# Moving the final layer-norm row scaling of all but the last batch element from VectorE to GpSimd, with a hand-back semaphore for the statistics buffers

A Trainium2 kernel in raw Bass, reviewed for correctness before it was run.

## The reference

~~~python
import numpy as np
import jax
import jax.numpy as jnp
def _softmax(x, axis=-1):
    return jax.nn.softmax(x, axis=axis)
def _gelu(x):
    return jax.nn.gelu(x, approximate=True)
def _silu(x):
    return jax.nn.silu(x)
def _sigmoid(x):
    return jax.nn.sigmoid(x)
def _layernorm(x, axis=-1, eps=1e-05):
    m = jnp.mean(x, axis=axis, keepdims=True)
    v = jnp.var(x, axis=axis, keepdims=True)
    return (x - m) / jnp.sqrt(v + eps)
def _scatter_add(tgt, idx, src, axis=0):
    return tgt.at[idx].add(src)
def _segment_sum(src, seg, n):
    return jax.ops.segment_sum(src, seg, n)
kernel_name = 'mk_adj_resnorm_d2_adj_r2_282e44'
def setup_inputs(seed: int=0):
    np.random.seed(seed)
    _w = jnp.asarray
    def _rec_inputs():
        import jax
        import jax.numpy as jnp
        _gk = jax.random.key(seed)
        x = -0.0002928 + 1 * jax.random.normal(jax.random.fold_in(_gk, 1), (8, 1024, 128), jnp.float32)
        _a = jax.random.bernoulli(jax.random.fold_in(_gk, 2), 0.00390625, (1024, 1024))
        _a = jnp.logical_or(_a, jnp.swapaxes(_a, -1, -2))
        _a = jnp.logical_or(_a, jnp.eye(1024, dtype=bool))
        _af = _a.astype(jnp.float32)
        _af = _af * jax.random.uniform(jax.random.fold_in(_gk, 3), (1024, 1024), jnp.float32, 0.05, 1)
        adj = _af
        return (x, adj)
    x, adj = _rec_inputs()
    def _L0_gnn_setup():
        import jax, jax.numpy as jnp
        import numpy as np
        N = 2048
        NFEAT, NHID, NCLASS = (128, 256, 128)
        B = 4
        def _slconv(x, adj, S, W):
            support = jnp.einsum('bnf,fh->bnh', x, W)
            weighting = adj * S
            return jnp.einsum('nm,bmh->bnh', weighting, support)
        key = jax.random.key(seed)
        ks = jax.random.split(key, 6)
        x = jax.random.normal(ks[0], (B, N, NFEAT), dtype=jnp.float32)
        adj = jax.random.uniform(ks[1], (N, N), dtype=jnp.float32)
        S = jnp.ones((N, N), dtype=jnp.float32)
        W1 = jax.random.normal(ks[2], (NFEAT, NHID), dtype=jnp.float32) / np.sqrt(NFEAT)
        W2 = jax.random.normal(ks[3], (NHID, 2 * NHID), dtype=jnp.float32) / np.sqrt(NHID)
        W3 = jax.random.normal(ks[4], (2 * NHID, NCLASS), dtype=jnp.float32) / np.sqrt(2 * NHID)
        return {'x': x, 'adj': adj, 'S': S, 'W1': W1, 'W2': W2, 'W3': W3}
    _L0_gnn_all = _L0_gnn_setup()
    _L0_gnn_in = {k: v for k, v in _L0_gnn_all.items() if k in ('W1', 'W2', 'W3')}
    del _L0_gnn_all
    def _L1_gnn_setup():
        import jax, jax.numpy as jnp
        import numpy as np
        B, T, D, H = (64, 1024, 128, 128)
        MAX_SKIP = 4
        def _lstm_last(Wih, Whh, bih, bhh, xs):
            N, _, Hd = xs.shape
            bias = bih + bhh
            def step(carry, x_t):
                h, c = carry
                g = x_t @ Wih.T + h @ Whh.T + bias
                i, f, gg, o = jnp.split(g, 4, axis=-1)
                c = jax.nn.sigmoid(f) * c + jax.nn.sigmoid(i) * jnp.tanh(gg)
                h = jax.nn.sigmoid(o) * jnp.tanh(c)
                return ((h, c), None)
            init = (jnp.zeros((N, Hd), xs.dtype), jnp.zeros((N, Hd), xs.dtype))
            (h_last, _), _ = jax.lax.scan(step, init, jnp.swapaxes(xs, 0, 1))
            return h_last
        key = jax.random.key(seed)
        ks = jax.random.split(key, 8)
        s = 0.05
        x = jax.random.normal(ks[0], (B, T, D), jnp.float32)
        adj = jax.random.uniform(ks[1], (T, T), jnp.float32) / T
        Wg0 = jax.random.normal(ks[2], (D, H), jnp.float32) * s
        bg0 = jnp.zeros((H,), jnp.float32)
        Wg1 = jax.random.normal(ks[3], (H, H), jnp.float32) * s
        bg1 = jnp.zeros((H,), jnp.float32)
        Wih = jax.random.normal(ks[4], (MAX_SKIP, 4 * H, H), jnp.float32) * s
        Whh = jax.random.normal(ks[5], (MAX_SKIP, 4 * H, H), jnp.float32) * s
        bih = jax.random.normal(ks[6], (MAX_SKIP, 4 * H), jnp.float32) * s
        bhh = jax.random.normal(ks[7], (MAX_SKIP, 4 * H), jnp.float32) * s
        return dict(x=x, adj=adj, Wg0=Wg0, bg0=bg0, Wg1=Wg1, bg1=bg1, Wih=Wih, Whh=Whh, bih=bih, bhh=bhh)
    _L1_gnn_all = _L1_gnn_setup()
    _L1_gnn_in = {k: v for k, v in _L1_gnn_all.items() if k in ('Wg0', 'bg0', 'Wg1', 'bg1', 'Wih', 'Whh', 'bih', 'bhh')}
    del _L1_gnn_all
    return {'x': x, 'adj': adj, 'L0_gnn_W1': _L0_gnn_in['W1'], 'L0_gnn_W2': _L0_gnn_in['W2'], 'L0_gnn_W3': _L0_gnn_in['W3'], 'L1_gnn_Wg0': _L1_gnn_in['Wg0'], 'L1_gnn_bg0': _L1_gnn_in['bg0'], 'L1_gnn_Wg1': _L1_gnn_in['Wg1'], 'L1_gnn_bg1': _L1_gnn_in['bg1'], 'L1_gnn_Wih': _L1_gnn_in['Wih'], 'L1_gnn_Whh': _L1_gnn_in['Whh'], 'L1_gnn_bih': _L1_gnn_in['bih'], 'L1_gnn_bhh': _L1_gnn_in['bhh']}
def reference(x, adj, L0_gnn_W1, L0_gnn_W2, L0_gnn_W3, L1_gnn_Wg0, L1_gnn_bg0, L1_gnn_Wg1, L1_gnn_bg1, L1_gnn_Wih, L1_gnn_Whh, L1_gnn_bih, L1_gnn_bhh):
    import jax
    import jax.numpy as jnp
    def _L0_gnn_ref(x, adj, S, W1, W2, W3):
        import jax, jax.numpy as jnp
        import numpy as np
        N = 2048
        NFEAT, NHID, NCLASS = (128, 256, 128)
        B = 4
        def _slconv(x, adj, S, W):
            support = jnp.einsum('bnf,fh->bnh', x, W)
            weighting = adj * S
            return jnp.einsum('nm,bmh->bnh', weighting, support)
        h = jax.nn.relu(_slconv(x, adj, S, W1))
        h = jax.nn.relu(_slconv(h, adj, S, W2))
        return _slconv(h, adj, S, W3)
    def _L1_gnn_ref(x, adj, Wg0, bg0, Wg1, bg1, Wih, Whh, bih, bhh):
        import jax, jax.numpy as jnp
        import numpy as np
        B, T, D, H = (64, 1024, 128, 128)
        MAX_SKIP = 4
        def _lstm_last(Wih, Whh, bih, bhh, xs):
            N, _, Hd = xs.shape
            bias = bih + bhh
            def step(carry, x_t):
                h, c = carry
                g = x_t @ Wih.T + h @ Whh.T + bias
                i, f, gg, o = jnp.split(g, 4, axis=-1)
                c = jax.nn.sigmoid(f) * c + jax.nn.sigmoid(i) * jnp.tanh(gg)
                h = jax.nn.sigmoid(o) * jnp.tanh(c)
                return ((h, c), None)
            init = (jnp.zeros((N, Hd), xs.dtype), jnp.zeros((N, Hd), xs.dtype))
            (h_last, _), _ = jax.lax.scan(step, init, jnp.swapaxes(xs, 0, 1))
            return h_last
        h = jax.nn.relu(jnp.einsum('ts,bsh->bth', adj, x @ Wg0 + bg0))
        h = jax.nn.relu(jnp.einsum('ts,bsh->bth', adj, h @ Wg1 + bg1))
        Bv, Tv, Hd = h.shape
        for p in range(1, MAX_SKIP + 1):
            nw = Tv // p
            wins = h[:, :nw * p, :].reshape(Bv * nw, p, Hd)
            last = _lstm_last(Wih[p - 1], Whh[p - 1], bih[p - 1], bhh[p - 1], wins)
            idx = jnp.arange(nw) * p + (p - 1)
            h = h.at[:, idx, :].set(last.reshape(Bv, nw, Hd))
        return h
    x = _layernorm(x + _L0_gnn_ref(x, adj, adj, L0_gnn_W1, L0_gnn_W2, L0_gnn_W3), axis=-1)
    x = _layernorm(x + _L1_gnn_ref(x, adj, L1_gnn_Wg0, L1_gnn_bg0, L1_gnn_Wg1, L1_gnn_bg1, L1_gnn_Wih, L1_gnn_Whh, L1_gnn_bih, L1_gnn_bhh), axis=-1)
    return x
_drawn_inputs = setup_inputs
def setup_inputs(seed=0):
    import zlib
    import numpy as np
    out = dict(_drawn_inputs(seed))
    spreads = {'L1_gnn_bg0': (0.0, 0.1), 'L1_gnn_bg1': (0.0, 0.487)}
    factors = {'L1_gnn_Whh': 8.0, 'L1_gnn_bih': 3.003, 'L1_gnn_bhh': 3.059}
    for name, (base, spread) in spreads.items():
        noise = np.random.default_rng([zlib.crc32(name.encode()), seed]).standard_normal(out[name].shape)
        drawn = base * np.exp(spread * noise) if base else spread * noise
        out[name] = jnp.asarray(drawn.astype(out[name].dtype))
    for name, factor in factors.items():
        out[name] = (out[name] * factor).astype(out[name].dtype)
    return out
~~~

## The kernel before

This version passed the check below.

Parts that the change does not touch are left out, as marked.

~~~python
from collections import namedtuple
from contextlib import ExitStack
import numpy as np
import concourse.bass as bass
import concourse.mybir as mybir
F32 = mybir.dt.float32
F32R = mybir.dt.float32r
I32 = mybir.dt.int32
ALU = mybir.AluOpType
ACT = mybir.ActivationFunctionType
P = 128
BANK = 512
BANKS = 8
HI, LO = 0, 1
EPS = 1e-5
NEWTON = 3
LN_STEPS = 2 + 3 + 3 * NEWTON
SKIPS = 4
GI, GF, GG, GO = range(4)
BLOCKS, RUNS = 4, 12
RUN, PITCH = 86, 88
PER_BLOCK = RUNS // BLOCKS
OPEN_BLOCK = PER_BLOCK * RUN
def node_order(n):
    return np.arange(n).reshape(n // BLOCKS, BLOCKS).T.reshape(n)
def build(nc, x, adj_t, w1, w2, w3, wg0, bg0, wg1, bg1, wih_t, whh_t, bih, bhh, out):
    B, N, F = x.shape
    H1, H2 = w1.shape[1], w2.shape[1]
    MT = N // P
    HALVES = N // BANK
    K2, K3 = H1 // P, H2 // P
    PAIRS = B // 2
# ... lines 33 to 35 left out
    with ctx:
        base = (nc.sbuf_base + 63) // 64 * 64
        top = [base]
        def place(nbytes):
            at = top[0]
            top[0] += (nbytes + 63) // 64 * 64
            return at
        def sb(name, shape, dt, at=None):
            size = 4 * int(np.prod(shape[1:]))
            return nc.alloc_sbuf_tensor_at(name, shape, dt, offset=place(size) if at is None else at)
        KB = 1024
        adj_at = place(2 * MT * N * 4)
        adj = sb("adj", [P, 2, MT, N], F32R, adj_at)
        square = sb("square", [P, MT, N], F32, adj_at + MT * N * 4)
        xb_at = place(4 * B * N)
        xb = sb("xb", [P, B, MT, F], F32, xb_at)
        node = sb("node", [P, 2, N], F32R)
        big_at = place(32 * KB)
# ... lines 54 to 74 left out
        WIDE, NARROW = BANK + 2, 4 * RUN
# ... lines 76 to 88 left out
        lstm_end[0] = adj_at
        ht_last = lstm("ht_last", [P, 2, N], F32R)
        hw_last = lstm("hw_last", [P, 2, RUNS * PITCH], F32R)
        hfull_last = lstm("hfull_last", [P, BLOCKS * OPEN_BLOCK], F32)
        hfull_late = lstm("hfull_late", [P, BLOCKS * OPEN_BLOCK], F32)
        gates_last = lstm("gates_last", [P, 5, WIDE], F32)
        hstep_last = lstm("hstep_last", [P, 2, BANK], F32R)
        assert lstm_end[0] <= adj_at + 2 * MT * N * 4
        hw_late = sb("hw_late", [P, 2, RUNS * PITCH], F32R, xb_at)
        OUT_BEFORE_LATE = 4
        assert 4 * 2 * RUNS * PITCH <= 3 * 4 * N
        wg_raw_at = place(2 * KB)
        wg_raw = sb("wg_raw", [P, 4, F], F32, wg_raw_at)
        wgs = sb("wgs", [P, 2, 2, F], F32R)
        cross_at = place(2 * KB)
        cross = sb("cross", [P, 2, 2, F], F32, cross_at)
        bparts = sb("bparts", [P, 2, 2, F], F32R, cross_at)
        bias0 = [sb("bias0_a", [P, BANK], F32, cross_at), sb("bias0_b", [P, BANK], F32, wg_raw_at)]
        brow = sb("brow", [P, 2, F], F32R)
        ident_f = sb("ident_f", [P, P], F32)
        ones = sb("ones", [P, P], F32R)
        lb_raw = sb("lb_raw", [P, 2, SKIPS * 4], F32)
        lb = sb("lb", [P, SKIPS * 4], F32)
        sel = sb("sel", [P, 4], F32)
        s3full = sb("s3full", [P, 2, F], F32)
        stats = sb("stats", [P, 16, 6], F32)
        mv = sb("mv", [P, 16, 2], F32)
        took_wait = sb("took_wait", [P, 2], F32)
        newton = sb("newton", [P, 3, 16], F32)
        assert top[0] <= nc.sbuf_usable_end
        ps = ctx.enter_context(nc.psum_tensor("ps", [P, BANKS, BANK], F32))
        def sem(name):
            return ctx.enter_context(nc.semaphore(name))
        x0_in = sem("x0_in")
        xr_in = sem("xr_in")
        adj_in = [sem(f"adj_in{m}") for m in range(MT)]
        w1_in = sem("w1_in")
        w0_in = sem("w0_in")
        lw_in = sem("lw_in")
        eye_set = sem("eye_set")
        const_set = sem("const_set")
        own = sem("own")
        ln_step = sem("ln_step")
        cell_step = sem("cell_step")
        sq_done = sem("sq_done")
        sq_act = sem("sq_act")
        adj_used = sem("adj_used")
        a_mm, a_hi, a_lo = sem("a_mm"), sem("a_hi"), sem("a_lo")
        a_ln = sem("a_ln")
        b_mm, b_hi, b_lo = sem("b_mm"), sem("b_hi"), sem("b_lo")
        acc_step = sem("acc_step")
        acc_hi, acc_lo = sem("acc_hi"), sem("acc_lo")
        sum_mm, sum_hi, sum_lo = sem("sum_mm"), sem("sum_hi"), sem("sum_lo")
        bias_mm, bias_set = sem("bias_mm"), sem("bias_set")
        bias_add = sem("bias_add")
        lw_hi, lw_lo = sem("lw_hi"), sem("lw_lo")
        gate_mm = sem("gate_mm")
        gate_act = sem("gate_act")
        cell_done = sem("cell_done")
        tanh_done = sem("tanh_done")
        h_done = sem("h_done")
        runs_set = sem("runs_set")
        fin_mm = sem("fin_mm")
        fin_add = sem("fin_add")
        shift_set = sem("shift_set")
        out_ready = sem("out_ready")
        half_ready = sem("half_ready")
        out_done = sem("out_done")
        A1, P1, A2, P2, P3, A3 = HALVES, MT * H1 // BANK, HALVES * K2, HALVES * K3, MT // 2, MT // 2
        A_MM = A1 + P1 + A2 + P2 + P3
        A_LO = A_MM + 1
        A_MM_PAIR, A_LO_PAIR = 2 * A_MM + A3, 2 * A_LO + A3
        A_HI_PAIR = 2 * A_LO
        A_PRE = 1 + MT + 2
        W1_AT = 5
        assert A_MM_PAIR % BANKS == 0
        def a_lo_of(q):
            if q < 0:
                return a_lo_of(q + A_MM_PAIR) - A_LO_PAIR
            if q >= 2 * A_MM:
                return 2 * A_LO + (q - 2 * A_MM) + 1
            j, r = divmod(q, A_MM)
            return j * A_LO + r + 1 + (r >= A1 + P1 + A2)
        LW = 2 * SKIPS - 1
        B_PRE = MT
        ADDED = 7
        B_MM = 8
        GB = 6
        def splits(slot):
            return slot < B - 1
        def b_lo_of(slot, r):
            return r + 1 + (r >= 6 and splits(slot))
        Step = namedtuple("Step", "stream p s w0 n back held")
        WINDOWS = {1: BANK, 2: N // 2, 3: 4 * RUN, 4: 3 * RUN}
        X, Y, Z = 0, 1, 2
        def step(stream, p, s, w0=0, back=None, held=False):
            return Step(stream, p, s, w0, WINDOWS[p], (2 if stream == X else 1) if back is None else back, held)
        def finished_by(item, begun):
            begun.append(item)
# ... lines 188 to 190 left out
        SLOT = [step(Y, 1, 0), ("stats", 3), ("adj_x", 0, 0, 8), ("ahead",), step(X, 3, 0),
# ... lines 192 to 197 left out
        DRAIN = [("adj_x", 0, 0, 4), step(Y, 1, 0, held=True), step(X, 3, 0), ("adj_x", 0, 4, 8),
# ... lines 199 to 203 left out
        LAST = [step(Z, 1, 0), step(Y, 3, 1, back=2, held=True), step(Z, 1, 0, BANK),
# ... lines 205 to 212 left out
        SLOTS = B + 1
        def items(slot):
            if slot == SLOTS - 1:
                return LAST
            full = DRAIN if slot == B - 1 else SLOT
# ... lines 218 to 245 left out
        def count(slot, name):
            return sum(item[0] == name for item in items(slot) if not isinstance(item, Step))
        def ends(u):
            return u.p == SKIPS and u.s == SKIPS - 1
        def cell_steps(u):
            return (2 if u.s > 0 else 0) + (0 if ends(u) else 2)
        PER_SLOT = {
# ... lines 253 to 258 left out
            "fin": lambda n: count(n, "fin"),
            "norm": lambda n: count(n, "scale") * LN_STEPS,
        }
        AHEAD = {k: [sum(f(m) for m in range(n)) for n in range(SLOTS + 1)] for k, f in PER_SLOT.items()}
        LOOP0 = 3
        TURNS = (B - 1 - LOOP0) // 2
        PER_TURN = {k: v[LOOP0 + 2] - v[LOOP0] for k, v in AHEAD.items()}
        assert PER_TURN["gate"] % GB == 0
        def ahead(what, slot, turn, more=0):
            n = AHEAD[what][slot] + more
            return n if turn is None else turn * PER_TURN[what] + n
        def batch_of(slot, turn, back):
            n = slot - back
            return n if turn is None else turn * 2 + n
        def slots(eng, body):
            for slot in range(LOOP0):
                body(slot, None)
            with eng.Fori(0, TURNS) as turn:
                for slot in (LOOP0, LOOP0 + 1):
                    body(slot, turn)
            for slot in range(LOOP0 + 2 * TURNS, SLOTS):
                body(slot, None)
        def before(slot, k, same):
            back, at = 0, k
            while True:
# ... lines 284 to 288 left out
                if slot - back < 1:
                    return None
                at = len(steps_of(slot - back))
        def needs(slot, k):
# ... lines 293 to 296 left out
            if u.p == 1:
                return None
            return before(slot, k, lambda v, b: b + v.back == u.back and (v.p, v.s) == (u.p - 1, u.p - 2))
        def span(u):
# ... lines 301 to 337 left out
        def _(sp):
            for m in range(MT):
                if m == 1:
                    sp.dma_start(xb[:, 0], x[0].rearrange("(t p) c -> p t c", p=P)).then_inc(x0_in, 16)
                if m == W1_AT:
                    sp.dma_start(w0_raw[:, 0:H1], w1).then_inc(w1_in, 16)
# ... lines 344 to 346 left out
            sp.dma_start(w0_raw[:, H1 + K2 * H2:].rearrange("p (k g) -> p k g", k=K3),
                         w3.rearrange("(k p) g -> p k g", p=P)).then_inc(w0_in, 16)
            for b in range(1, B):
                sp.dma_start(xb[:, b], x[b].rearrange("(t p) c -> p t c", p=P)).then_inc(xr_in, 16)
            for k, small in enumerate((wg0, wg1, bg0, bg1)):
                sp.dma_start(wg_raw[:, k, :], small).then_inc(lw_in, 16)
            sp.dma_start(lb_raw[:, 0, :], bih).then_inc(lw_in, 16)
            sp.dma_start(lb_raw[:, 1, :], bhh).then_inc(lw_in, 16)
            sp.dma_start(lw_raw[:, 0:SKIPS, :], wih_t.rearrange("s f g -> f s g")).then_inc(lw_in, 16)
            sp.dma_start(lw_raw[:, SKIPS:, :], whh_t[1:].rearrange("s f g -> f s g")).then_inc(lw_in, 16)
            sp.wait_ge(a_mm, PAIRS * A_MM_PAIR - A3)
            for m in range(MT):
                sp.dma_start(adj_raw[:, m, :], adj_t[m * P:(m + 1) * P, :]).then_inc(adj_in[m], 16)
            with sp.Fori(0, B - 1) as b:
                sp.wait_ge(out_ready, b + 1)
                sp.dma_start(out[bass.ds(b, 1)].rearrange("b (t p) c -> p (b t) c", p=P),
                             xb[:, bass.ds(b, 1)].rearrange("p b t c -> p (b t) c")
                             ).then_inc(out_done, 16)
            for v, done in ((0, (out_ready, B)), (1, (half_ready, 1))):
                sp.wait_ge(*done)
                sp.dma_start(out[B - 1].rearrange("(t p) c -> p t c", p=P)[:, 4 * v:4 * v + 4, :],
                             xb[:, B - 1, 4 * v:4 * v + 4, :]).then_inc(out_done, 16)
            sp.wait_ge(out_done, 16 * (B + 1))
        @block.gpsimd
        def _(pool):
            nc.gpsimd.memset(ident_f[:], 1.0).then_inc(eye_set, 1)
            pool.wait_ge(eye_set, 1)
            nc.gpsimd.affine_select(out=ident_f[:], in_=ident_f[:], compare_op=ALU.is_equal, fill=0.0,
                                    base=0, pattern=[[-1, P]], channel_multiplier=1).then_inc(eye_set, 1)
            back = 1
            for slot in range(back, SLOTS):
                steps = steps_of(slot)
                ready = max(k for k, u in enumerate(steps) if u.p == 1 and u.back == back)
                if slot - back < B - 2:
                    ready = max([ready] + [k for k, u in enumerate(steps) if (u.p, u.s) == (4, 2)])
                if slot - back == B - 2:
                    pool.wait_ge(out_done, 16 * OUT_BEFORE_LATE)
                pool.wait_ge(h_done, AHEAD["unit"][slot] + ready + 1)
                of, to = h_in(slot, back), runs_in(slot, back)
                for i in (HI, LO):
                    last = nc.gpsimd.tensor_copy(half_of_runs(to[:, i, :], 0), f32(spread(of, i * N, [[N // 2, 2]])))
                last.then_inc(runs_set, 1)
        @block.tensor
        def _(pe):
            def product(dst, stat, mov, start, stop):
                pe.matmul(dst, stat(HI), mov(HI), start=start, stop=False)
                pe.matmul(dst, stat(HI), mov(LO), start=False, stop=False)
                return pe.matmul(dst, stat(LO), mov(HI), start=False, stop=stop)
            def adj_by(dst, src, half, m0=0, m1=MT, tile_ready=None):
                for m in range(m0, m1):
                    if tile_ready is not None:
                        tile_ready(m)
                    last = product(dst, lambda i: src(i, m),
                                   lambda i: adj[:, i, m, half * BANK:(half + 1) * BANK], m == 0, m == MT - 1)
                return last
            def pair_products(it, first=False):
                waited = [-A_PRE]
                def lo_reached(n):
                    if n > waited[0]:
                        waited[0] = n
                        pe.wait_ge(a_lo, it * A_LO_PAIR + (A_PRE + n))
                def bank_free(q):
                    lo_reached(a_lo_of(q - BANKS))
                for j in range(2):
                    q = j * A_MM
                    if j == 1:
                        lo_reached(a_lo_of(A1 + P1 + A2 - 1) + 1)
                    elif first:
                        lo_reached(1 - A_PRE)
                    if first and j == 0:
                        for m in range(MT):
                            lo_reached(1 + (m + 1) + (m >= W1_AT) - A_PRE)
# ... lines 419 to 443 left out
                    for half in range(HALVES):
                        for k in range(K2):
# ... lines 446 to 448 left out
                            adj_by(ps[:, q % BANKS, :], lambda i, m: h1[:, i, m, k * P:(k + 1) * P], half,
                                   tile_ready=h1_ready if half == 0 and k == 0 else None).then_inc(a_mm, 1)
                            q += 1
                    y2_unit = h1_unit + P1
# ... lines 453 to 495 left out
            pair_products(0, first=True)
            with pe.Fori(1, PAIRS) as it:
                pair_products(it)
            def bias_product(dst, stat, mov, start):
                return pe.matmul(dst, stat, mov, start=start, stop=True)
            def pe_slot(slot, turn):
# ... lines 502 to 506 left out
                def bank_free(r):
                    if r >= 2:
                        lo_reached(b_lo_of(slot, r - 2))
                    elif slot == 0 and r == 1:
                        pe.wait_ge(a_lo, A_PRE + PAIRS * A_LO_PAIR)
                    elif slot >= 3:
                        pe.wait_ge(fin_add, ahead("fin", slot, turn, r - 1))
                def mm_unit(r):
                    return ps[:, GB + r % 2, :]
                if slot == 0:
                    pe.wait_ge(a_lo, A_PRE + PAIRS * A_LO_PAIR - 1)
                if 0 < slot < B:
                    lo_reached(0)
                k, gate, n_fin, begun = 0, 0, 0, False
                for item in items(slot):
# ... lines 522 to 558 left out
                    elif item[0] == "adj_x":
# ... lines 560 to 564 left out
                        last = adj_by(mm_unit(half), lambda i, m: node[:, i, m * P:(m + 1) * P], half, m0, m1,
                                      tile_split if slot == 0 and half == 0 else None)
                        if m1 == MT:
                            last.then_inc(b_mm, 1)
# ... lines 569 to 632 left out
        def _(act):
            def x_hi(batch, done):
                src = xb[:, batch:batch + 1] if isinstance(batch, int) else xb[:, bass.ds(batch, 1)]
                nc.scalar.activation(node[:, HI, :], src.rearrange("p b t c -> p (b t c)"),
                                     ACT.Copy).then_inc(done, 1)
            act.wait_ge(x0_in, 16)
            nc.scalar.activation(node[:, HI, :], xb[:, 0].rearrange("p t c -> p (t c)"),
                                 ACT.Copy).then_inc(a_hi, 1)
            for m in range(MT):
# ... lines 642 to 654 left out
            nc.scalar.activation(w3s[:, :, HI, :], w0_raw[:, H1 + K2 * H2:].rearrange("p (k g) -> p k g", k=K3),
                                 ACT.Copy).then_inc(a_hi, 1)
            with act.Fori(0, PAIRS) as it:
                for j in range(2):
                    mm0 = it * A_MM_PAIR + j * A_MM
# ... lines 660 to 687 left out
            for m in range(MT):
                act.wait_ge(adj_in[m], 32)
                if m < MT - 1:
                    act.wait_ge(adj_used, (PAIRS - 1) * (MT - 1) + (m + 1))
                else:
                    act.wait_ge(a_mm, PAIRS * A_MM_PAIR)
                nc.scalar.activation(adj[:, HI, m, :], adj_raw[:, m, :], ACT.Copy).then_inc(b_hi, 1)
            act.wait_ge(acc_step, ADDED - 1)
            nc.scalar.activation(h0[:, HI, :], tile_sum[:], ACT.Copy).then_inc(acc_hi, 1)
            def act_slot(slot, turn):
# ... lines 698 to 701 left out
                for item in items(slot):
                    if isinstance(item, Step):
                        u = item
                        at = span(u)
                        back = place_before(slot, k)
                        if back is not None:
                            act.wait_ge(h_done, ahead("unit", slot, turn, k - back + 1))
                        for g in gates_of(u.s):
# ... lines 710 to 723 left out
                    if item[0] == "weights":
                        act.wait_ge(lw_in, 16 * 8)
                        act.wait_ge(b_lo, MT)
                        for i in range(LW):
                            nc.scalar.activation(lw[:, HI, i, :], lw_raw[:, i, :], ACT.Copy).then_inc(lw_hi, 1)
                    cols = None if len(item) == 1 else slice(item[1] * BANK, (item[1] + 1) * BANK)
                    if item[0] == "adj_x" and item[3] == MT:
                        hi_part(item[1], z[:, HI, cols], ACT.Copy)
# ... lines 732 to 742 left out
                    elif item[0] == "adj_h" and item[3] == MT:
                        hi_part(4 + item[1], z[:, HI, cols], ACT.Copy)
                    elif item[0] == "split":
                        x_hi(batch_of(slot, turn, -1), b_hi)
                    elif item[0] == "wg1":
                        hi_part(6 + item[1], h0[:, HI, cols], ACT.Relu)
            slots(act, act_slot)
            act.wait_ge(shift_set, 1)
            for t in range(4, MT):
                last = nc.scalar.activation(xb[:, B - 1, t, :], xb[:, B - 1, t, :], ACT.Identity,
                                            bias=newton[:, 2, t:t + 1], scale=newton[:, 1, t:t + 1])
            last.then_inc(half_ready, 1)
        @block.vector
        def _(dve):
            def lo_part(dst, src, hi, done):
                nc.vector.tensor_tensor(dst, src, f32(hi), ALU.subtract).then_inc(done, 1)
            def lo_relu(dst, src, hi, done):
                nc.vector.scalar_tensor_tensor(out=dst, in0=src, scalar=0.0, in1=f32(hi), op0=ALU.max,
                                               op1=ALU.subtract).then_inc(done, 1)
            def pick(b, n):
                return slice(b, b + n) if isinstance(b, int) else bass.ds(b, n)
            def x_lo(batch, done):
                src = xb[:, batch:batch + 1] if isinstance(batch, int) else xb[:, bass.ds(batch, 1)]
                lo_part(node[:, LO, :], src.rearrange("p b t c -> p (b t c)"), node[:, HI, :], done)
            def row_stats(groups):
                nc.vector.memset(took_wait[:, 0:1], 0.0)
                for g, rows in groups:
                    last = nc.vector.bn_stats(stats[:, g, :], rows)
                return last
            def group_stats(groups, at, rows_last=None):
                (rows_last or row_stats(groups)).then_inc(ln_step, 1)
                dve.wait_ge(ln_step, at + 1)
                nc.vector.memset(took_wait[:, 1:2], 0.0)
                for g, _ in groups:
                    last = nc.vector.bn_aggr(mv[:, g, :], stats[:, g, :])
                last.then_inc(ln_step, 1)
            def inverse_root(groups, at):
                g0, g1 = groups[0][0], groups[-1][0] + 1
                v, y, t = (newton[:, i, g0:g1] for i in range(3))
                as_int = lambda ap: ap.bitcast(I32)
                dve.wait_ge(ln_step, at + 2)
                nc.vector.tensor_scalar(v, mv[:, g0:g1, 1], EPS, None, ALU.add).then_inc(ln_step, 1)
                dve.wait_ge(ln_step, at + 3)
                nc.vector.tensor_scalar(as_int(t), as_int(v), 1, None,
                                        ALU.logical_shift_right).then_inc(ln_step, 1)
                dve.wait_ge(ln_step, at + 4)
                nc.vector.tensor_scalar(as_int(y), as_int(t), -1.0, float(0x5F3759DF), ALU.mult,
                                        ALU.add).then_inc(ln_step, 1)
                for i in range(NEWTON):
                    dve.wait_ge(ln_step, at + (5 + 3 * i))
                    nc.vector.scalar_tensor_tensor(out=t, in0=y, scalar=-0.5, in1=v, op0=ALU.mult,
                                                   op1=ALU.mult).then_inc(ln_step, 1)
                    dve.wait_ge(ln_step, at + (5 + 3 * i + 1))
                    nc.vector.tensor_tensor(t, t, y, ALU.mult).then_inc(ln_step, 1)
                    dve.wait_ge(ln_step, at + (5 + 3 * i + 2))
                    nc.vector.scalar_tensor_tensor(out=y, in0=t, scalar=1.5, in1=y, op0=ALU.add,
                                                   op1=ALU.mult).then_inc(ln_step, 1)
            def scale_rows(groups, at, done):
                dve.wait_ge(ln_step, at + LN_STEPS)
                for g, rows in groups:
                    last = nc.vector.tensor_scalar(rows, rows, mv[:, g, 0:1], newton[:, 1, g:g + 1],
                                                   ALU.subtract, ALU.mult)
                last.then_inc(done, 1)
            def square_tile(m):
                dve.wait_ge(adj_in[m], 16)
                nc.vector.tensor_tensor(square[:, m, :], square[:, m, :], square[:, m, :],
                                        ALU.mult).then_inc(sq_done, 1)
            square_tile(0)
            dve.wait_ge(a_hi, 1)
            lo_part(node[:, LO, :], xb[:, 0].rearrange("p t c -> p (t c)"), node[:, HI, :], a_lo)
            for m in range(MT):
                if m % 2 and m + 1 < MT:
# ... lines 815 to 821 left out
            nc.vector.tensor_tensor(w2s[:, LO, :, :].rearrange("p k g -> p (k g)"), w0_raw[:, H1:H1 + K2 * H2],
                                    f32(w2s[:, HI, :, :]).rearrange("p k g -> p (k g)"), ALU.subtract)
            lo_part(w3s[:, :, LO, :], w0_raw[:, H1 + K2 * H2:].rearrange("p (k g) -> p k g", k=K3),
                    w3s[:, :, HI, :], a_lo)
            A_OWN = 2 * (2 * P3)
            def pair(it, first=False):
                own0 = it * A_OWN + own_pre
                if not first:
                    pair_sums(it - 1)
                    pair_stats(it - 1)
                for j in range(2):
# ... lines 833 to 839 left out
                    for half in range(HALVES):
# ... lines 841 to 843 left out
                        q, n_hi = q + 1, n_hi + 1
                        if half == 0 and j == 0 and not first:
                            inverse_root(pair_rows(it - 1), (it - 1) * LN_STEPS)
                    for u in range(P1):
                        hi_ready()
                        lo_relu(h1[:, LO, 2 * u:2 * u + 2, :].rearrange("p t g -> p (t g)"), bank(),
                                h1[:, HI, 2 * u:2 * u + 2, :].rearrange("p t g -> p (t g)"), a_lo)
                        q, n_hi = q + 1, n_hi + 1
                    if j == 0 and not first:
                        scale_rows(pair_rows(it - 1), (it - 1) * LN_STEPS, a_ln)
                    for half in range(HALVES):
                        for k in range(K2):
# ... lines 856 to 882 left out
            def pair_sums(it):
                for u in range(A3):
                    q = 2 * A_MM + u
                    dve.wait_ge(a_mm, it * A_MM_PAIR + (q + 1))
                    rows = xb[:, pick(it * 2, 2), 2 * u:2 * u + 2, :]
                    nc.vector.tensor_tensor(rows, rows, ps[:, q % BANKS, :].rearrange(
                        "p (t j c) -> p j t c", t=2, j=2), ALU.add).then_inc(a_lo, 1)
            def pair_rows(it):
                return [(MT * j + t, xb[:, pick(it * 2 + j, 1), t, :].rearrange("p b c -> p (b c)"))
                        for j in range(2) for t in range(MT)]
            def pair_stats(it):
                dve.wait_ge(a_lo, it * A_LO_PAIR + (A_PRE + A_LO_PAIR))
                group_stats(pair_rows(it), it * LN_STEPS)
            own_pre = 0
            pair(0, first=True)
# ... lines 898 to 905 left out
            dve.wait_ge(own, A_OWN + 2)
            nc.vector.tensor_tensor(wgs[:, LO, :, :], wg_raw[:, 0:2, :], f32(wgs[:, HI, :, :]), ALU.subtract)
            nc.vector.tensor_tensor(bparts[:, LO, :, :], wg_raw[:, 2:4, :], f32(bparts[:, HI, :, :]),
                                    ALU.subtract)
            nc.vector.tensor_scalar(brow[:], f32(bparts[:, HI, :, :]), sel[:, 2:3], None,
                                    ALU.mult).then_inc(own, 1)
            dve.wait_ge(own, A_OWN + 3)
            nc.vector.scalar_tensor_tensor(out=brow[:].rearrange("p a c -> p (a c)"),
                                           in0=f32(bparts[:, LO, :, :]).rearrange("p a c -> p (a c)"),
                                           scalar=sel[:, 3:4], in1=f32(brow[:]).rearrange("p a c -> p (a c)"),
                                           op0=ALU.mult, op1=ALU.add)
            nc.vector.memset(f32(ones[:]), 1.0).then_inc(const_set, 1)
            own_pre = 3
            with dve.Fori(1, PAIRS) as it:
                pair(it)
            for m in range(MT):
# ... lines 922 to 927 left out
                if m == MT - 1:
                    pair_sums(PAIRS - 1)
                dve.wait_ge(b_hi, m + 1)
                lo_part(adj[:, LO, m, :], adj_raw[:, m, :], adj[:, HI, m, :], b_lo)
            dve.wait_ge(acc_hi, 1)
            lo_part(h0[:, LO, :], tile_sum[:], h0[:, HI, :], acc_lo)
            own_pre += PAIRS * A_OWN
            dve.wait_ge(acc_lo, 1)
            def dve_slot(slot, turn):
# ... lines 937 to 943 left out
                for item in items(slot):
                    if isinstance(item, Step):
# ... lines 946 to 951 left out
                        if u.s == 0:
                            nc.vector.tensor_tensor(work(4), work(GI), work(GG), ALU.mult).then_inc(cell_done, 1)
                        else:
                            nc.vector.tensor_tensor(work(GI), work(GI), work(GG), ALU.mult).then_inc(cell_step, 1)
                            dve.wait_ge(gate_act, ahead("gate", slot, turn, gate + 3))
                            nc.vector.tensor_tensor(work(GF), work(GF), work(4), ALU.mult).then_inc(cell_step, 1)
                            n_cell += 2
                            step_reached(n_cell)
                            nc.vector.tensor_tensor(work(4), work(GI), work(GF), ALU.add).then_inc(cell_done, 1)
                        gate += len(gates_of(u.s))
                        for v in finished_by(u, begun):
# ... lines 963 to 965 left out
                            if ends(v):
                                block = full_in(slot, v.back)[:, (BLOCKS - 1) * OPEN_BLOCK:]
                                nc.vector.tensor_tensor(
                                    block.rearrange("q (v a) -> q a v", a=PER_BLOCK),
                                    h.rearrange("q (a v) -> q a v", a=PER_BLOCK),
                                    tanh.rearrange("q (a v) -> q a v", a=PER_BLOCK), ALU.mult).then_inc(h_done, 1)
                                continue
                            nc.vector.tensor_tensor(h, h, tanh, ALU.mult).then_inc(cell_step, 1)
                            step_reached(n_cell + 1)
                            if v.s < v.p - 1:
# ... lines 976 to 1005 left out
                    if item[0] == "pair_stats":
                        pair_stats(PAIRS - 1)
                        inverse_root(pair_rows(PAIRS - 1), (PAIRS - 1) * LN_STEPS)
                    if item[0] == "pair_scale":
                        scale_rows(pair_rows(PAIRS - 1), (PAIRS - 1) * LN_STEPS, a_ln)
                    cols = None if len(item) == 1 else slice(item[1] * BANK, (item[1] + 1) * BANK)
                    if item[0] == "adj_x" and item[3] == MT:
                        hi_ready(item[1] + 1)
                        lo_part(z[:, LO, cols], ps[:, GB + item[1], :], z[:, HI, cols], b_lo)
                    elif item[0] == "rowsum":
                        dve.wait_ge(sum_hi, 1)
                        nc.vector.tensor_tensor(h0[:, LO, :], ps[:, 0:2, :].rearrange("p a c -> p (a c)"),
                                                f32(h0[:, HI, :]), ALU.subtract)
                        nc.vector.tensor_scalar(rowsum[:], f32(h0[:, HI, :]), sel[:, 0:1], None,
                                                ALU.mult).then_inc(own, 1)
                        dve.wait_ge(own, own_pre + 1)
                        nc.vector.scalar_tensor_tensor(
                            out=rowsum[:], in0=f32(h0[:, LO, :]), scalar=sel[:, 1:2], in1=f32(rowsum[:]),
                            op0=ALU.mult, op1=ALU.add).then_inc(sum_lo, 1)
                    elif item[0] == "wg0":
                        if slot == 0:
                            dve.wait_ge(bias_set, 1 + item[1])
                        dve.wait_ge(b_mm, ahead("mm", slot, turn, 2 + item[1] + 1))
                        unit = ps[:, GB + item[1], :]
                        nc.vector.tensor_tensor(unit, unit, bias0[item[1]][:], ALU.add).then_inc(bias_add, 1)
                        hi_ready(2 + item[1] + 1)
                        lo_relu(node[:, LO, cols], ps[:, GB + item[1], :], node[:, HI, cols], b_lo)
                    elif item[0] == "adj_h" and item[3] == MT:
                        hi_ready(4 + item[1] + 1)
                        lo_part(z[:, LO, cols], ps[:, GB + item[1], :], z[:, HI, cols], b_lo)
                    elif item[0] == "split":
                        hi_ready(7)
                        x_lo(batch_of(slot, turn, -1), b_lo)
                    elif item[0] == "wg1":
                        hi_ready(7 + splits(slot) + item[1])
                        lo_relu(h0[:, LO, cols], ps[:, GB + item[1], :], h0[:, HI, cols], b_lo)
                    elif item[0] == "fin":
                        _, v, back = item
                        dve.wait_ge(fin_mm, ahead("fin", slot, turn, n_fin + 1))
                        rows = xb[:, pick(batch_of(slot, turn, back), 1), 4 * v:4 * v + 4, :].rearrange(
                            "p b t c -> p (b t c)")
                        nc.vector.tensor_tensor(rows, rows, ps[:, GB + v, :], ALU.add).then_inc(fin_add, 1)
                        n_fin += 1
                    elif item[0] in ("stats", "root", "scale", "part"):
                        b = batch_of(slot, turn, item[-1])
                        groups = [(t, xb[:, pick(b, 1), t, :].rearrange("p b c -> p (b c)")) for t in range(MT)]
                        at = ahead("norm", slot, turn, (PAIRS + n_norm) * LN_STEPS)
                        if item[0] == "stats":
                            dve.wait_ge(fin_add, ahead("fin", slot, turn, n_fin))
                            group_stats(groups, at)
                        elif item[0] == "part":
                            v = item[1]
                            dve.wait_ge(fin_add, ahead("fin", slot, turn, n_fin))
                            last = row_stats(groups[4 * v:4 * v + 4])
                            if v == 1:
                                group_stats(groups, at, last)
                        elif item[0] == "root":
                            inverse_root(groups, at)
                            if slot == B - 1:
                                dve.wait_ge(out_done, 16 * OUT_BEFORE_LATE)
                        elif slot - item[1] == B - 1:
                            dve.wait_ge(ln_step, at + LN_STEPS)
                            nc.vector.scalar_tensor_tensor(
                                out=newton[:, 2, 4:MT], in0=mv[:, 4:MT, 0], scalar=-1.0, in1=newton[:, 1, 4:MT],
                                op0=ALU.mult, op1=ALU.mult).then_inc(shift_set, 1)
                            scale_rows(groups[0:4], at, out_ready)
                        else:
                            scale_rows(groups, at, out_ready)
                            n_norm += 1
            slots(dve, dve_slot)
def kernel(x, adj, L0_gnn_W1, L0_gnn_W2, L0_gnn_W3, L1_gnn_Wg0, L1_gnn_bg0, L1_gnn_Wg1, L1_gnn_bg1,
           L1_gnn_Wih, L1_gnn_Whh, L1_gnn_bih, L1_gnn_bhh):
    import concourse.bacc as bacc
    from concourse.bass_utils import run_bass_kernel_spmd
    def rows(b):
        return np.broadcast_to(b, (P, b.shape[0]))
    def per_feature(b):
        return np.asarray(b).reshape(SKIPS, 4, P).transpose(2, 0, 1).reshape(P, SKIPS * 4)
    order = node_order(np.shape(x)[1])
    host = {
        "x": np.asarray(x)[:, order], "adj_t": np.asarray(adj).T[order][:, order], "w1": L0_gnn_W1, "w2": L0_gnn_W2, "w3": L0_gnn_W3,
        "wg0": L1_gnn_Wg0, "bg0": rows(np.asarray(L1_gnn_bg0)), "wg1": L1_gnn_Wg1,
        "bg1": rows(np.asarray(L1_gnn_bg1)), "wih_t": np.asarray(L1_gnn_Wih).transpose(0, 2, 1),
        "whh_t": np.asarray(L1_gnn_Whh).transpose(0, 2, 1), "bih": per_feature(L1_gnn_bih),
        "bhh": per_feature(L1_gnn_bhh),
    }
    nc = bacc.Bacc("TRN2", target_bir_lowering=False, num_devices=1)
    arrays, args = {}, []
    for name, a in host.items():
        a = np.ascontiguousarray(a)
        arrays[f"in_{name}"] = a
        args.append(nc.dram_tensor(f"in_{name}", a.shape, mybir.dt.from_np(a.dtype), kind="ExternalInput").ap())
    out = nc.dram_tensor("out_0", tuple(np.shape(x)), F32, kind="ExternalOutput").ap()
    build(nc, *args, out)
    r = run_bass_kernel_spmd(nc, [arrays], core_ids=[0])
    return r.results[0]["out_0"][:, np.argsort(order)]
~~~

## The change

VectorE is the busy engine in the LSTM slots, so the eight per-tile scale operations that finish the output layer norm are handed to the mostly idle GpSimd for batch elements 0 to 6. GpSimd waits on `ln_step` for the mean and inverse root, scales `xb[:, n]` in place and raises `out_ready` for the output DMA. A new semaphore, `norm_free`, with a small marker memset, tells VectorE when `mv` and `newton` may be overwritten for the next element. The last element keeps its split VectorE and ScalarE scaling.

~~~diff
--- before.py
+++ after.py
@@ -114,8 +114,9 @@
         stats = sb("stats", [P, 16, 6], F32)
         mv = sb("mv", [P, 16, 2], F32)
         took_wait = sb("took_wait", [P, 2], F32)
         newton = sb("newton", [P, 3, 16], F32)
+        pool_mark = sb("pool_mark", [P, 1], F32)
         assert top[0] <= nc.sbuf_usable_end
         ps = ctx.enter_context(nc.psum_tensor("ps", [P, BANKS, BANK], F32))
         def sem(name):
             return ctx.enter_context(nc.semaphore(name))
@@ -151,8 +152,9 @@
         fin_mm = sem("fin_mm")
         fin_add = sem("fin_add")
         shift_set = sem("shift_set")
         out_ready = sem("out_ready")
+        norm_free = sem("norm_free")
         half_ready = sem("half_ready")
         out_done = sem("out_done")
         A1, P1, A2, P2, P3, A3 = HALVES, MT * H1 // BANK, HALVES * K2, HALVES * K3, MT // 2, MT // 2
         A_MM = A1 + P1 + A2 + P2 + P3
@@ -372,10 +374,21 @@
             nc.gpsimd.memset(ident_f[:], 1.0).then_inc(eye_set, 1)
             pool.wait_ge(eye_set, 1)
             nc.gpsimd.affine_select(out=ident_f[:], in_=ident_f[:], compare_op=ALU.is_equal, fill=0.0,
                                     base=0, pattern=[[-1, P]], channel_multiplier=1).then_inc(eye_set, 1)
+            nc.gpsimd.memset(pool_mark[:], 0.0).then_inc(norm_free, 1)
+            def scale_element(n):
+                pool.wait_ge(ln_step, (PAIRS + n + 1) * LN_STEPS)
+                for t in range(MT):
+                    last = nc.gpsimd.tensor_scalar(xb[:, n, t, :], xb[:, n, t, :], mv[:, t, 0:1],
+                                                   newton[:, 1, t:t + 1], ALU.subtract, ALU.mult)
+                last.then_inc(out_ready, 1)
+                pool.wait_ge(out_ready, n + 1)
+                nc.gpsimd.memset(pool_mark[:], 0.0).then_inc(norm_free, 1)
             back = 1
             for slot in range(back, SLOTS):
+                if 3 <= slot < SLOTS - 1:
+                    scale_element(slot - 3)
                 steps = steps_of(slot)
                 ready = max(k for k, u in enumerate(steps) if u.p == 1 and u.back == back)
                 if slot - back < B - 2:
                     ready = max([ready] + [k for k, u in enumerate(steps) if (u.p, u.s) == (4, 2)])
@@ -385,8 +398,10 @@
                 of, to = h_in(slot, back), runs_in(slot, back)
                 for i in (HI, LO):
                     last = nc.gpsimd.tensor_copy(half_of_runs(to[:, i, :], 0), f32(spread(of, i * N, [[N // 2, 2]])))
                 last.then_inc(runs_set, 1)
+            for n in (B - 3, B - 2):
+                scale_element(n)
         @block.tensor
         def _(pe):
             def product(dst, stat, mov, start, stop):
                 pe.matmul(dst, stat(HI), mov(HI), start=start, stop=False)
@@ -768,11 +783,13 @@
                 nc.vector.memset(took_wait[:, 0:1], 0.0)
                 for g, rows in groups:
                     last = nc.vector.bn_stats(stats[:, g, :], rows)
                 return last
-            def group_stats(groups, at, rows_last=None):
+            def group_stats(groups, at, rows_last=None, free=None):
                 (rows_last or row_stats(groups)).then_inc(ln_step, 1)
                 dve.wait_ge(ln_step, at + 1)
+                if free is not None:
+                    dve.wait_ge(norm_free, free)
                 nc.vector.memset(took_wait[:, 1:2], 0.0)
                 for g, _ in groups:
                     last = nc.vector.bn_aggr(mv[:, g, :], stats[:, g, :])
                 last.then_inc(ln_step, 1)
@@ -1051,15 +1068,15 @@
                         groups = [(t, xb[:, pick(b, 1), t, :].rearrange("p b c -> p (b c)")) for t in range(MT)]
                         at = ahead("norm", slot, turn, (PAIRS + n_norm) * LN_STEPS)
                         if item[0] == "stats":
                             dve.wait_ge(fin_add, ahead("fin", slot, turn, n_fin))
-                            group_stats(groups, at)
+                            group_stats(groups, at, free=b + 1)
                         elif item[0] == "part":
                             v = item[1]
                             dve.wait_ge(fin_add, ahead("fin", slot, turn, n_fin))
                             last = row_stats(groups[4 * v:4 * v + 4])
                             if v == 1:
-                                group_stats(groups, at, last)
+                                group_stats(groups, at, last, free=B)
                         elif item[0] == "root":
                             inverse_root(groups, at)
                             if slot == B - 1:
                                 dve.wait_ge(out_done, 16 * OUT_BEFORE_LATE)
@@ -1069,9 +1086,8 @@
                                 out=newton[:, 2, 4:MT], in0=mv[:, 4:MT, 0], scalar=-1.0, in1=newton[:, 1, 4:MT],
                                 op0=ALU.mult, op1=ALU.mult).then_inc(shift_set, 1)
                             scale_rows(groups[0:4], at, out_ready)
                         else:
-                            scale_rows(groups, at, out_ready)
                             n_norm += 1
             slots(dve, dve_slot)
 def kernel(x, adj, L0_gnn_W1, L0_gnn_W2, L0_gnn_W3, L1_gnn_Wg0, L1_gnn_bg0, L1_gnn_Wg1, L1_gnn_bg1,
            L1_gnn_Wih, L1_gnn_Whh, L1_gnn_bih, L1_gnn_bhh):
~~~

## The check

The check is the build for the chip, then a run in the instruction-level simulator with its race detector on. The run must end, and the outputs must be finite and agree with the reference within bounds. The ways it can end:

A. it passes
B. a data race: two accesses to the same memory (SBUF, PSUM or DRAM) that nothing orders, a PSUM bank conflict among them
C. a semaphore race: a wait that different increments can meet, or an increment or clear that is not ordered with a wait and can change what the wait sees
D. deadlock or hang: instructions wait on each other for ever, whether the build finds the cycle, the simulator stops, or the run times out
E. NaN or inf turns up in an output or on the way
F. wrong values: finite, but they differ from the reference by more than the check allows
G. a read of memory that was never written or still holds another tile's data, or an access out of bounds
H. the build refuses the kernel: no space, an operand or instruction that the hardware rules do not allow, or a check of the builder such as low-precision accumulation
I. the chip stops the program with an error

## The review, before the run

Here B = 8, SLOTS = 9, LOOP0 = 3 and TURNS = 2.

**`mv` and `newton`.** VectorE writes them and GpSimd now reads them. GpSimd waits `ln_step >= (PAIRS + n + 1) * LN_STEPS`, which is the last Newton write of element n. VectorE waits `norm_free >= b + 1` before `bn_aggr`. `norm_free` is 1 after the first memset and n + 2 after `scale_element(n)`, so element b waits for the scaling of element b-1. In the loop b is `turn*2 + slot - 3`, giving 0 to 3. Element 7 uses `free=B` = 8, which is 1 + 7. The early `ln_step` increment from the next `bn_stats` is harmless, because one in-order engine makes all of them. Safe.

**`xb[:, n]`.** The `fin` add and the statistics precede the final `ln_step` increment, and the DMA follows `out_ready`. The marker memset follows `pool.wait_ge(out_ready, n + 1)`. Safe.

**`out_ready`.** It now has two producers. GpSimd makes 7 increments. VectorE's eighth comes after `norm_free >= 8`, so the order is total. Safe.

**Deadlock.** In slots 3 to 7 GpSimd blocks on that slot's root before its run copy. `stats` is second in SLOT, and ordinary slots copy only after step (4,2). In slot 7 VectorE's own guard for `hw_late` already sits at the root, so the root should precede the steps that use the runs. In slot 8 the copy needs only the third step, and elements 5 and 6 follow. Some items are not shown, so a little doubt remains.

**Operands.** GpSimd touches SBUF only, with fp32 [P,1] scalars that share a dtype. The arithmetic is the same as before. `pool_mark` adds one small slot, and the space assert still covers it.

**`out_done` (least trust).** `hw_late` lies over `xb` elements 0 to 2: 8448 bytes against 12288. Two waits guard that reuse, both for `16 * OUT_BEFORE_LATE` = 64. VectorE's comes straight after `inverse_root` in slot 7. GpSimd's is under `if slot - back == B - 2`, also slot 7.

All output DMAs increment this one semaphore, and SP issues each one in its loop on `out_ready` alone, without waiting for the previous one. The Trainium skill's DMA page says a DMA raises its semaphore piecemeal from up to 16 engines, that completion is not FIFO per issuing engine, and that two DMAs in flight on one semaphore can satisfy a wait meant for the first. A value of 64 therefore means "DMAs 0 to 3 landed" only if DMA 4 cannot be issued before they have landed.

The old code ensured that. VectorE waited for 64 in `root`, and only afterwards did `scale_rows` for element 4 raise `out_ready` to 5. This also explains waiting for four outputs when only three are overwritten.

The new code breaks it. In slot 7 GpSimd calls `scale_element(4)` at the top of the iteration, before its own `out_done` wait. That call needs only `ln_step`, which VectorE completes before reaching its own `out_done` wait. `out_ready` becomes 5, SP issues DMA 4, and up to 80 increments are possible while both waits still ask for 64. Up to 16 may be missing from DMAs 0 to 3 when a wait passes, for example 48 + 8 + 8. No line orders DMA 4's issue after either wait, since `norm_free >= 5` carries nothing about `out_done`.

In simulated time DMA 3 started a slot earlier and has almost surely finished, so values would come out right. A detector that judges by ordering should still report waits that different increments can meet. It might report the unordered overwrite of `xb` as a data race instead, or treat one queue as FIFO and pass.

The repair is to make GpSimd wait for `out_done >= 64` before `scale_element(4)`, and to order VectorE's wait before DMA 4 or give early outputs their own semaphore.

Chances: A 20%, B 8%, C 62%, D 5%, E 0.5%, F 1%, G 0.5%, H 2.5%, I 0.5%.

Forecast: C.

## The result

The version failed with a semaphore race.

~~~text
SemaphoreRace: SP (I-158) increments semaphore 151:out_done from 64 to 80 and is not ordered after DVE (I-7701)'s wait for it >= 64, which can be met by SP (I-158) (incremented it to 16), SP (I-158) (incremented it to 32), SP (I-158) (incremented it to 48), SP (I-158) (incremented it to 64) and also by SP (I-158) (incremented it to 32), SP (I-158) (incremented it to 48), SP (I-158) (incremented it to 64) and this update: on hardware the wait may pass after either.
~~~

## The repair

A later version passed the same check. Against the failing version:

~~~diff
--- before.py
+++ after.py
@@ -149,19 +149,19 @@
         tanh_done = sem("tanh_done")
         h_done = sem("h_done")
         runs_set = sem("runs_set")
         fin_mm = sem("fin_mm")
         fin_add = sem("fin_add")
         shift_set = sem("shift_set")
         out_ready = sem("out_ready")
         norm_free = sem("norm_free")
         half_ready = sem("half_ready")
-        out_done = sem("out_done")
+        out_early, out_done = sem("out_early"), sem("out_done")
         A1, P1, A2, P2, P3, A3 = HALVES, MT * H1 // BANK, HALVES * K2, HALVES * K3, MT // 2, MT // 2
         A_MM = A1 + P1 + A2 + P2 + P3
         A_LO = A_MM + 1
         A_MM_PAIR, A_LO_PAIR = 2 * A_MM + A3, 2 * A_LO + A3
         A_HI_PAIR = 2 * A_LO
         A_PRE = 1 + MT + 2
         W1_AT = 5
         assert A_MM_PAIR % BANKS == 0
         def a_lo_of(q):
@@ -353,28 +353,32 @@
             for k, small in enumerate((wg0, wg1, bg0, bg1)):
                 sp.dma_start(wg_raw[:, k, :], small).then_inc(lw_in, 16)
             sp.dma_start(lb_raw[:, 0, :], bih).then_inc(lw_in, 16)
             sp.dma_start(lb_raw[:, 1, :], bhh).then_inc(lw_in, 16)
             sp.dma_start(lw_raw[:, 0:SKIPS, :], wih_t.rearrange("s f g -> f s g")).then_inc(lw_in, 16)
             sp.dma_start(lw_raw[:, SKIPS:, :], whh_t[1:].rearrange("s f g -> f s g")).then_inc(lw_in, 16)
             sp.wait_ge(a_mm, PAIRS * A_MM_PAIR - A3)
             for m in range(MT):
                 sp.dma_start(adj_raw[:, m, :], adj_t[m * P:(m + 1) * P, :]).then_inc(adj_in[m], 16)
-            with sp.Fori(0, B - 1) as b:
+            def store(b, done):
                 sp.wait_ge(out_ready, b + 1)
                 sp.dma_start(out[bass.ds(b, 1)].rearrange("b (t p) c -> p (b t) c", p=P),
-                             xb[:, bass.ds(b, 1)].rearrange("p b t c -> p (b t) c")
-                             ).then_inc(out_done, 16)
+                             xb[:, bass.ds(b, 1)].rearrange("p b t c -> p (b t) c")).then_inc(done, 16)
+            with sp.Fori(0, OUT_BEFORE_LATE) as b:
+                store(b, out_early)
+            with sp.Fori(OUT_BEFORE_LATE, B - 1) as b:
+                store(b, out_done)
             for v, done in ((0, (out_ready, B)), (1, (half_ready, 1))):
                 sp.wait_ge(*done)
                 sp.dma_start(out[B - 1].rearrange("(t p) c -> p t c", p=P)[:, 4 * v:4 * v + 4, :],
                              xb[:, B - 1, 4 * v:4 * v + 4, :]).then_inc(out_done, 16)
-            sp.wait_ge(out_done, 16 * (B + 1))
+            sp.wait_ge(out_early, 16 * OUT_BEFORE_LATE)
+            sp.wait_ge(out_done, 16 * (B + 1 - OUT_BEFORE_LATE))
         @block.gpsimd
         def _(pool):
             nc.gpsimd.memset(ident_f[:], 1.0).then_inc(eye_set, 1)
             pool.wait_ge(eye_set, 1)
             nc.gpsimd.affine_select(out=ident_f[:], in_=ident_f[:], compare_op=ALU.is_equal, fill=0.0,
                                     base=0, pattern=[[-1, P]], channel_multiplier=1).then_inc(eye_set, 1)
             nc.gpsimd.memset(pool_mark[:], 0.0).then_inc(norm_free, 1)
             def scale_element(n):
                 pool.wait_ge(ln_step, (PAIRS + n + 1) * LN_STEPS)
@@ -387,19 +391,19 @@
             back = 1
             for slot in range(back, SLOTS):
                 if 3 <= slot < SLOTS - 1:
                     scale_element(slot - 3)
                 steps = steps_of(slot)
                 ready = max(k for k, u in enumerate(steps) if u.p == 1 and u.back == back)
                 if slot - back < B - 2:
                     ready = max([ready] + [k for k, u in enumerate(steps) if (u.p, u.s) == (4, 2)])
                 if slot - back == B - 2:
-                    pool.wait_ge(out_done, 16 * OUT_BEFORE_LATE)
+                    pool.wait_ge(out_early, 16 * OUT_BEFORE_LATE)
                 pool.wait_ge(h_done, AHEAD["unit"][slot] + ready + 1)
                 of, to = h_in(slot, back), runs_in(slot, back)
                 for i in (HI, LO):
                     last = nc.gpsimd.tensor_copy(half_of_runs(to[:, i, :], 0), f32(spread(of, i * N, [[N // 2, 2]])))
                 last.then_inc(runs_set, 1)
             for n in (B - 3, B - 2):
                 scale_element(n)
         @block.tensor
         def _(pe):
@@ -1073,19 +1077,19 @@
                         elif item[0] == "part":
                             v = item[1]
                             dve.wait_ge(fin_add, ahead("fin", slot, turn, n_fin))
                             last = row_stats(groups[4 * v:4 * v + 4])
                             if v == 1:
                                 group_stats(groups, at, last, free=B)
                         elif item[0] == "root":
                             inverse_root(groups, at)
                             if slot == B - 1:
-                                dve.wait_ge(out_done, 16 * OUT_BEFORE_LATE)
+                                dve.wait_ge(out_early, 16 * OUT_BEFORE_LATE)
                         elif slot - item[1] == B - 1:
                             dve.wait_ge(ln_step, at + LN_STEPS)
                             nc.vector.scalar_tensor_tensor(
                                 out=newton[:, 2, 4:MT], in0=mv[:, 4:MT, 0], scalar=-1.0, in1=newton[:, 1, 4:MT],
                                 op0=ALU.mult, op1=ALU.mult).then_inc(shift_set, 1)
                             scale_rows(groups[0:4], at, out_ready)
                         else:
                             n_norm += 1
             slots(dve, dve_slot)
~~~

## Which parts matter

Each of these was run through the same check:

- only the part of the repair at lines 158 to 158 (from `out_done = sem("out_done")`) of the failing version: failed with a semaphore race, as before
- the repair without its part at lines 362 to 366 (from `with sp.Fori(0, B - 1) as b:`) of the failing version: deadlocked ("DeadlockException: Deadlock detected! / simulate(): machine quiescent with 17 timeline(s) still parked — deadlock: /   core 0 I-247: parked on SemWait { wait: SyncWait { sync_type: semaphore, id: 151, ant_name: Some("out_early"), wait_mode: sem_ge_imm, wait_value: Some(64), wait_reg: None }, receive_overhead_ns: 8 }")
- the repair without its part at lines 371 to 371 (from `sp.wait_ge(out_done, 16 * (B + 1))`) of the failing version: deadlocked ("DeadlockException: Deadlock detected! / simulate(): machine quiescent with 5 timeline(s) still parked — deadlock: /   core 0 I-8137: parked on SemWait { wait: SyncWait { sync_type: semaphore, id: 152, ant_name: Some("out_done"), wait_mode: sem_ge_imm, wait_value: Some(144), wait_reg: None }, receive_overhead_ns: 0 }")
- the repair without its part at lines 396 to 396 (from `pool.wait_ge(out_done, 16 * OUT_BEFORE_LATE)`) of the failing version: deadlocked ("DeadlockException: Deadlock detected! / simulate(): machine quiescent with 20 timeline(s) still parked — deadlock: /   core 0 I-268: parked on SemWait { wait: SyncWait { sync_type: semaphore, id: 152, ant_name: Some("out_done"), wait_mode: sem_ge_imm, wait_value: Some(64), wait_reg: None }, receive_overhead_ns: 8 }")
- the repair without its part at lines 1082 to 1082 (from `dve.wait_ge(out_done, 16 * OUT_BEFORE_LATE)`) of the failing version: deadlocked ("DeadlockException: Deadlock detected! / simulate(): machine quiescent with 29 timeline(s) still parked — deadlock: /   core 0 I-272: parked on SemWait { wait: SyncWait { sync_type: semaphore, id: 143, ant_name: Some("h_done"), wait_mode: sem_ge_imm, wait_value: Some(72), wait_reg: None }, receive_overhead_ns: 35 }")

## Why

**The fault.** All nine output DMAs count on one semaphore, `out_done`. Two waits ask it for `16 * OUT_BEFORE_LATE` = 64, and both take that to mean that outputs 0 to 3 have landed, so that `hw_late` may overwrite the front of `xb`. The number means this only if output 4 cannot be counted before those four have landed.

Before the change, VectorE saw to that in its own program order. In slot 7 it ran `inverse_root(groups, at)`, then `dve.wait_ge(out_done, 16 * OUT_BEFORE_LATE)`. Only afterwards did `scale_rows(groups, at, out_ready)` raise `out_ready` to 5, the value SP needs before it issues DMA 4. The first four DMAs were therefore complete before the fifth existed.

The change deletes that `scale_rows` and scales on GpSimd. Slots 3 to 7 call `scale_element(slot - 3)`, so slot 7 scales element 4. That call waits on `ln_step`, whose last increment for element 4 VectorE makes inside `inverse_root`, ahead of its own `out_done` wait. GpSimd's `out_done` wait also comes later, further down the same trip. GpSimd can thus raise `out_ready` to 5 and SP can issue DMA 4 while both waits are open.

This matches the message. I-158 is the `dma_start` in SP's loop, and its fifth trip moves `out_done` from 64 to 80. DVE's wait for 64 can be met by 16, 32, 48 and 64, or by the later three and "this update", with part of an earlier DMA still missing.

**The repair.** SP's loop is split: trips 0 to 3 count on `out_early` and trips 4 to 6 on `out_done`. Both `hw_late` guards now ask `out_early` for 64, which is all it can ever reach. No later DMA can stand in for an earlier one, so this is a cure and not a silencing. The GpSimd scaling stays where the change put it.

The final waits follow from the split. The old total was 16 × 9 = 144. It is now 64 on `out_early` and 16 × 5 = 80 on `out_done`.

**What the runs decide.** Declaring `out_early` alone leaves the race as it was. Each of the other four parts is needed for the rest to run:

- Without the split loop nothing increments `out_early`, and a wait for 64 parks on it.
- Without the new final waits SP waits for 144 on a semaphore that stops at 80.
- Without the GpSimd line, GpSimd in slot 7 waits for `out_done` 64. Only DMA 4's 16 can have arrived. Elements 5 and 6 are scaled by `for n in (B - 3, B - 2):`, later in GpSimd's own code, so the wait blocks what would help to meet it.
- Without the VectorE line, VectorE by the same count cannot pass its slot 7 wait. The printed line shows an instruction parked on `h_done`, which VectorE raises. This fits GpSimd waiting behind VectorE, though the excerpt does not name the engine.

`pool_mark`, `norm_free` and the `free` arguments have nothing to do with the fault and are unchanged in the passing version.

**Not settled.** The message names only VectorE's wait. By the code GpSimd's is open to the same substitution, but no run shows the checker reporting it alone. A smaller repair may exist: GpSimd waiting for `out_done` 64 before `scale_element(4)`, so that output 4 again follows the first four (not run).

## On a chip

It could do harm: the Trainium skill's page on DMA bandwidth and descriptors says that two DMAs in flight on one semaphore can satisfy a wait meant for the first, with stale data observed on trn2. Here the writes to `hw_late` could then replace `xb` rows that an early output DMA had not finished reading, giving wrong output rows. By the code DMA 4 comes long after DMAs 0 to 2, so this looks unlikely in practice, and no chip run is shown.

## The review in hindsight

The review named both the fault and the letter. The deciding step was asking what the old placement had guaranteed: "VectorE waited for 64 in `root`, and only afterwards did `scale_rows` for element 4 raise `out_ready` to 5." From there it showed that `scale_element(4)` need not follow either `out_done` wait and counted that 80 increments were possible against waits for 64. The tool's message shows this for VectorE's wait.

The repair it proposed was heavier than its own argument needs. If GpSimd waits for 64 before `scale_element(4)`, output 4 cannot be issued until the first four have landed, and VectorE's wait is then covered too, just as VectorE's wait covered GpSimd's in the version that passed (by the code; not run). Its alternative of a separate semaphore for the early outputs is what the passing version uses.

## What to carry to other kernels

When work moves to another engine, list what its old place in program order protected besides its own data; here a wait that stood before the moved work also held back the next DMA on a shared semaphore. For each wait on a semaphore that several DMAs raise, check that no later DMA can be issued before the wait has passed or before the DMAs it counts are known to have landed, because DMA increments arrive piecemeal and a later one can fill the count. If that order cannot be kept, consider giving the awaited group its own semaphore, check that each wait asks for the group's full total, and move every increment and every wait together: leaving out any one of them here led to a deadlock.
